# A change to a kernel

A Trainium2 kernel in Tile for eight cores. Each change is traced through the code before it is run; then its result is given, and at the end why.

## The inputs

From the reference program:

~~~python
kernel_name = 'mk_flamingo_gated_d1_seqx_r4_ec1fc5'
~~~

The reference program's inputs, by name, type and shape, before any split over the cores:

~~~text
x: bfloat16 [32, 256, 256]
ctx_1024: bfloat16 [32, 77, 256]
g_xattn: bfloat16 [1]
g_ffn: bfloat16 [1]
L0_xattn_ln_g: bfloat16 [256]
L0_xattn_ln_b: bfloat16 [256]
L0_xattn_w_in: bfloat16 [1024, 256]
L0_xattn_wp_w1: bfloat16 [128, 256]
L0_xattn_wp_b1: bfloat16 [128]
L0_xattn_wp_ln_g: bfloat16 [128]
L0_xattn_wp_ln_b: bfloat16 [128]
L0_xattn_wp_w2: bfloat16 [3, 128]
L0_xattn_wp_b2: bfloat16 [3]
L0_xattn_w_out: bfloat16 [256, 1024]
L0_xattn_b_out: bfloat16 [256]
L0_ffn_Wq: bfloat16 [256, 256]
L0_ffn_Wk: bfloat16 [256, 256]
L0_ffn_Wv: bfloat16 [256, 256]
L0_ffn_Wo: bfloat16 [256, 256]
L0_ffn_Wff: bfloat16 [256, 256]
~~~

## The kernel

This version passes the check below.

~~~python
import contextlib
import numpy as np
import concourse.bass as bass
from concourse import mybir
from concourse.libnrt import (
    PhysicalAddress,
    get_dma_mask_from_physical,
    logical_to_physical_core_id,
)
BF = mybir.dt.bfloat16
F32 = mybir.dt.float32
I32 = mybir.dt.int32
ALU = mybir.AluOpType
ACT = mybir.ActivationFunctionType
AX = mybir.AxisListType
NB = 4
M = 77
H = 8
NTOK = 8192.0
NCTX = 32.0 * 77.0
CH = ("core_a", "core_b", "hbm")
def input_shard_spec():
    return {
        "x": (CH, None, None),
        "ctx_1024": (CH, None, None),
    }
def _const_table():
    t = np.zeros((128, 400), np.float32)
    eye = np.eye(128, dtype=np.float32)
    t[:, 0:128] = eye
    t[:, 128:256] = eye - 1.0 / 128.0
    t[:, 256:384] = 1.0 - eye
    p = np.arange(128)
    odd = (p // 16) % 2
    t[:, 388] = 1.0
    t[:, 390] = (1 - odd) / 16.0
    t[:, 391] = odd / 16.0
    t[:, 392] = p % 32 == 16
    t[:, 393] = p % 32 == 0
    t[:, 394] = 1 - odd
    t[:, 395] = odd
    t[77, 387] = 1.0
    t[:, 388] = 1.0
    return t
def _send_to_rank0(tc, cc, dst_of_rank, src, sem, acquire):
    for arm in tc.SwitchCoreId([mybir.EngineType.Pool], n=256):
        rank = arm.logical % 8
        if rank == 0:
            cc.wait_inc(sem, acquire[1], acquire=[acquire[0]])
            continue
        root = logical_to_physical_core_id(
            arm.logical - rank, arm.node_id_4 & 1, trn_type="TRN2"
        )
        pa = PhysicalAddress.from_phys(root, node_id=arm.node_id_4)
        mask = get_dma_mask_from_physical(arm.pa.phys, root)
        engines = [e for e in range(16) if mask >> e & 1][:8]
        cc.remote_dma(
            dst_of_rank(rank),
            src,
            remote_sem=sem,
            pid=pa.pnc,
            routing_id=arm.pa.rid,
            dma_engine_mask=sum(1 << e for e in engines),
        )
def kernel(tc, ins, outs):
    nc = tc.nc
    V, S, G, T = nc.vector, nc.scalar, nc.gpsimd, nc.tensor
    out = outs[0]
    x, ctx = ins["x"], ins["ctx_1024"]
    table = nc.inline_tensor(_const_table(), name="ctab")
    with contextlib.ExitStack() as es:
        cp = es.enter_context(tc.sbuf_pool(name="const", bufs=1))
        wk = es.enter_context(tc.sbuf_pool(name="work", bufs=2))
        psA = es.enter_context(tc.psum_pool(name="psA", bufs=2))
        psB = es.enter_context(tc.psum_pool(name="psB", bufs=4))
        dr = es.enter_context(tc.tile_pool(name="dr", bufs=1, space=bass.MemoryType.DRAM))
        def big():
            return psA.tile([128, 1024], F32, name="big")
        def mm():
            return psB.tile([128, 512], F32, name="mm")
        def st():
            return mm()
        def q4(name, shape, dt=BF):
            return wk.tile(shape, dt, name=name, tag="q4", bufs=14)
        gat = cp.tile([128, NB, 8, 512], BF, name="gat")
        g8 = cp.tile([128, 8, 2, 260], BF, name="g8")
        cc = es.enter_context(
            tc.collective(
                replica_groups=[list(range(8))],
                shared_outs=[gat[:], g8[:]],
                sems=1 + NB,
            )
        )
        pid = nc.sync.partition_id()
        xs = cp.tile([128, NB, 2, 256], BF, name="xs")
        ctab = cp.tile([128, 400], F32, name="ctabs")
        gb = cp.tile([128, 2, 256], BF, name="gb")
        cx = cp.tile([M, NB, 256], BF, name="cx")
        nc.sync.dma_start(out=xs[:, 0:2], in_=x[0:2].rearrange("b (p j) d -> p b j d", j=2))
        nc.scalar.dma_start(out=xs[:, 2:4], in_=x[2:4].rearrange("b (p j) d -> p b j d", j=2))
        nc.sync.dma_start(out=cx[:], in_=ctx.rearrange("b m d -> m b d"))
        nc.scalar.dma_start(out=gb[:, 0, :], in_=ins["L0_xattn_ln_g"][:].partition_broadcast(128))
        nc.scalar.dma_start(out=gb[:, 1, :], in_=ins["L0_xattn_ln_b"][:].partition_broadcast(128))
        nc.sync.dma_start(out=ctab[:], in_=table[:, :])
        win = q4("win", [128, H, 256])
        nc.sync.dma_start(out=win[:], in_=ins["L0_xattn_w_in"].rearrange("(h d) k -> d h k", h=H))
        wout = q4("wout", [128, 2, 1024])
        nc.sync.dma_start(out=wout[:], in_=ins["L0_xattn_w_out"].rearrange("(o p) k -> p o k", o=2))
        gg = cp.tile([128, 2], BF, name="gg")
        G.dma_start(out=gg[:, 0:1], in_=ins["g_xattn"][:].partition_broadcast(128))
        G.dma_start(out=gg[:, 1:2], in_=ins["g_ffn"][:].partition_broadcast(128))
        w1 = cp.tile([128, 256], BF, name="w1")
        nc.sync.dma_start(out=w1[:], in_=ins["L0_xattn_wp_w1"][:, :])
        wqkv = cp.tile([128, 3, 2, 256], BF, name="wqkv")
        for i, n in enumerate(("Wq", "Wk", "Wv")):
            nc.sync.dma_start(out=wqkv[:, i], in_=ins["L0_ffn_" + n].rearrange("(k p) c -> p k c", k=2))
        wof = cp.tile([128, 2, 512], BF, name="wof")
        nc.sync.dma_start(out=wof[:, :, 0:256], in_=ins["L0_ffn_Wo"].rearrange("(k p) c -> p k c", k=2))
        wff = cp.tile([128, 2, 256], BF, name="wff")
        nc.sync.dma_start(out=wff[:], in_=ins["L0_ffn_Wff"].rearrange("(k p) c -> p k c", k=2))
        wpr = cp.tile([8, 3, 128], BF, name="wpr")
        for i, n in enumerate(("wp_b1", "wp_ln_g", "wp_ln_b")):
            nc.sync.dma_start(out=wpr[:, i], in_=ins["L0_xattn_" + n][:].partition_broadcast(8))
        w2 = cp.tile([8, 3, 128], BF, name="w2")
        nc.sync.dma_start(out=w2[:], in_=ins["L0_xattn_wp_w2"][:, :].partition_broadcast(8))
        b2 = cp.tile([8, 3], BF, name="b2")
        nc.sync.dma_start(out=b2[:], in_=ins["L0_xattn_wp_b2"][:].partition_broadcast(8))
        bo = cp.tile([128, 256], BF, name="bo")
        nc.sync.dma_start(out=bo[:], in_=ins["L0_xattn_b_out"][:].partition_broadcast(128))
        cpow = cp.tile([128, 2, 32], F32, name="cpow")
        V.memset(cpow[:, 0], -0.5)
        V.memset(cpow[:, 1], 0.5)
        ones_b = cp.tile([128, 1], BF, name="ones_b")
        V.memset(ones_b[:], 1.0)
        mean_b = cp.tile([128, 1], BF, name="mean_b")
        V.memset(mean_b[:], 1.0 / 128.0)
        ones8 = cp.tile([8, 128], F32, name="ones8")
        V.memset(ones8[:], 1.0)
        y = cp.tile([128, NB * 2, 258], BF, name="y")
        G.memset(y[:, :, 256:258], 1.0)
        pay = cp.tile([128, 2, 260], BF, name="pay")
        G.memset(pay[:], 0.0)
        tg = cp.tile([128, 2], F32, name="tg")
        def rsqrt(o, i, col=0):
            p, n = o.shape[0], o.shape[1]
            G.tensor_tensor(o, i, cpow[0:p, col, 0:n], op=ALU.pow)
        def ln_stats(xin, ntile, rows, double, tagn):
            mv = wk.tile([128, 4, 2], F32, name="mv", tag=tagn + "mv")
            bs = wk.tile([128, 4, 6], F32, name="bs", tag=tagn + "bs")
            for t in range(ntile):
                V.bn_stats(bs[0:rows, t], xin[:, t, :])
            for t in range(ntile):
                V.bn_aggr(mv[0:rows, t], bs[0:rows, t])
            rs = wk.tile([128, 4], F32, name="rs", tag=tagn + "rs")
            vv = wk.tile([128, 4], F32, name="vv", tag=tagn + "vv")
            if double:
                V.tensor_scalar(vv[0:rows, 0:ntile], mv[0:rows, 0:ntile, 1], 1.0 + 1e-5, 1e-10, op0=ALU.mult, op1=ALU.add)
            else:
                V.tensor_scalar(vv[0:rows, 0:ntile], mv[0:rows, 0:ntile, 1], 1e-5, None, op0=ALU.add)
            rsqrt(rs[0:rows, 0:ntile], vv[0:rows, 0:ntile])
            return mv, rs
        def ln_apply(o, xin, ntile, rows, mv, rs):
            for t in range(ntile):
                V.tensor_scalar(o[:, t, :], xin[:, t, :], mv[0:rows, t, 0:1], rs[0:rows, t : t + 1], op0=ALU.subtract, op1=ALU.mult)
        def ln_apply_act(o, xin, ntile, rows, mv, rs, tagn):
            nb = wk.tile([128, 4], F32, name="nb", tag=tagn + "nb")
            V.scalar_tensor_tensor(nb[0:rows, 0:ntile], mv[0:rows, 0:ntile, 0], -1.0, rs[0:rows, 0:ntile], op0=ALU.mult, op1=ALU.mult)
            for t in range(ntile):
                S.activation(o[:, t, :], xin[:, t, :], ACT.Identity, scale=rs[0:rows, t : t + 1], bias=nb[0:rows, t : t + 1])
        fill = cp.tile([128, 512], BF, name="fill")
        V.memset(fill[:], 0.0)
        def warm(p, n):
            for _ in range(n):
                T.matmul(p[:, 0:512], fill[:, 0:128], fill[:], start=True, stop=True)
        def keep(n, pool=mm):
            warm(pool(), n)
        cb = cp.tile([128, 384], BF, name="cb")
        G.tensor_copy(cb[:], ctab[:, 0:384])
        ident = cb[:, 0:128]
        tmat = cb[:, 0:256]
        offd = cb[:, 256:384]
        e77, ones_f = (ctab[:, c : c + 1] for c in (387, 388))
        qmask, qone, kmask = ([ctab[:, c + e : c + e + 1] for e in range(2)] for c in (390, 392, 394))
        S.activation(tg[:], gg[:], ACT.Tanh)
        xst = []
        for g in range(2):
            xg = xs[:, 2 * g : 2 * g + 2].rearrange("p b j d -> p (b j) d")
            xst.append((xg, ln_stats(xg, 4, 128, True, "l1")))
        wT = cp.tile([128, 2, H, 128], BF, name="wT")
        wcT = cp.tile([128, 2, H, 128], BF, name="wcT")
        wbar = cp.tile([128, 2, H], BF, name="wbar")
        def w_in_part(k, q):
            for c in range(2):
                h0 = 4 * q + 2 * c
                p = mm()
                for i in range(2):
                    T.matmul(p[:, i * 256 : i * 256 + 256], win[:, h0 + i, k * 128 : k * 128 + 128], tmat, start=True, stop=True)
                pv = p[:].rearrange("p (i c) -> p i c", i=2)
                S.copy(wT[:, k, h0 : h0 + 2], pv[:, :, 0:128])
                S.copy(wcT[:, k, h0 : h0 + 2], pv[:, :, 128:256])
        yh = [q4("yh", [128, 4, 256]) for g in range(2)]
        yc = cp.tile([M, NB, 256], BF, name="yc")
        ych = q4("ych", [M, NB, 256])
        cps = big()
        warm(cps, 16)
        def y_scale(g):
            yb = y[:, 4 * g : 4 * g + 4, 0:256]
            V.tensor_tensor(yh[g][:], yh[g][:], gb[:, 0:1, :].to_broadcast([128, 4, 256]), op=ALU.mult)
            V.tensor_tensor(yb, yh[g][:], gb[:, 1:2, :].to_broadcast([128, 4, 256]), op=ALU.add)
        def cov(g):
            for t in range(4 * g, 4 * g + 4):
                for mh in range(2):
                    T.matmul(cps[:, mh * 512 : mh * 512 + 257], y[:, t, mh * 128 : mh * 128 + 128], y[:, t, 0:257], start=(t == 0), stop=(t == 7))
        with tc.high_priority():
            ln_apply(yh[0], xst[0][0], 4, 128, *xst[0][1])
            ln_apply_act(yh[1], xst[1][0], 4, 128, *xst[1][1], "l1")
            y_scale(0)
            cov(0)
            y_scale(1)
            cov(1)
            cst = ln_stats(cx, NB, M, False, "lc")
            ln_apply_act(ych, cx, NB, M, *cst, "lc")
            V.tensor_tensor(ych[:], ych[:], gb[0:M, 0:1, :].to_broadcast([M, NB, 256]), op=ALU.mult)
            V.tensor_tensor(yc[:], ych[:], gb[0:M, 1:2, :].to_broadcast([M, NB, 256]), op=ALU.add)
            ps = st()
            for k in range(2):
                for b in range(NB):
                    T.matmul(ps[:, k : k + 1], yc[:, b, k * 128 : k * 128 + 128], ones_b[0:M], start=(b == 0), stop=(b == NB - 1))
            S.copy(pay[:, :, 0:257], cps[:].rearrange("p (a b) -> p a b", a=2)[:, :, 0:257])
            S.copy(pay[:, :, 257], ps[:, 0:2])
            inc = cc.remote_dma_broadcast_einops(
                g8[:].rearrange("p r a b -> p r (a b)"), pay[:].rearrange("p a b -> p (a b)"), remote_sem=cc.sems[0], repeat="R p f -> S p R f"
            )
            cc.wait_inc(cc.sems[0], inc, acquire=[g8[:]])
        w_in_part(0, 0)
        w_in_part(0, 1)
        w_in_part(1, 0)
        w_in_part(1, 1)
        ps = st()
        for k in range(2):
            for h in range(H):
                T.matmul(ps[:, k * 8 + h : k * 8 + h + 1], win[:, h, k * 128 : k * 128 + 128], mean_b[:], start=True, stop=True)
        S.copy(wbar[:].rearrange("p k h -> p (k h)"), ps[:, 0:16])
        def y_transposed(b):
            yT = wk.tile([128, 2, 256], BF, name="yT", bufs=4)
            p = psB.tile([128, 2, 256], BF, name="trp2", tag="mm")
            for k in range(2):
                for j in range(2):
                    T.transpose(p[:, k, j * 128 : j * 128 + 128], y[:, 2 * b + j, k * 128 : k * 128 + 128], ident)
            V.tensor_copy(yT[:], p[:])
            return yT
        yTs = [y_transposed(0), y_transposed(1)]
        ycT = cp.tile([128, 2, NB, M], BF, name="ycT")
        ycp = psB.tile([128, 2, NB, 128], BF, name="ycp", tag="mm")
        for b in range(NB):
            for k in range(2):
                T.transpose(ycp[:, k, b, 0:M], yc[:, b, k * 128 : k * 128 + 128], ident[0:M, 0:M])
        V.tensor_copy(ycT[:], ycp[:, :, :, 0:M])
        def stats_in(ps, rows, n, tagn):
            sq = wk.tile([128, 2, 32], F32, name="hsq", tag=tagn + "a")
            V.tensor_copy(sq[0:rows, :, 0:n], ps[0:rows, 0 : 2 * n].rearrange("p (a n) -> p a n", a=2))
            return sq
        def head_stats(sq, rows, n, rinv, ratio, tagn):
            nt = wk.tile([128, 3, 32], F32, name="nwt", tag=tagn + "c")
            y0, a, c = (nt[0:rows, k, 0:n] for k in range(3))
            i = sq[0:rows, 0, 0:n]
            t = wk.tile([128, 2, 32], F32, name="hst", tag=tagn + "b")
            t0, t1 = t[0:rows, 0, 0:n], t[0:rows, 1, 0:n]
            V.tensor_scalar(a.bitcast(I32), i.bitcast(I32), 1, None, op0=ALU.logical_shift_right)
            V.tensor_tensor(t0, sq[0:rows, 1, 0:n], sq[0:rows, 1, 0:n], op=ALU.mult)
            V.tensor_scalar(y0.bitcast(I32), a.bitcast(I32), -1, 0x5F3759DF, op0=ALU.mult, op1=ALU.add)
            V.scalar_tensor_tensor(t0, t0, -128.0, i, op0=ALU.mult, op1=ALU.add)
            V.scalar_tensor_tensor(a, y0, -0.5, y0, op0=ALU.mult, op1=ALU.mult)
            V.tensor_scalar(t0, t0, 1.0 / 127.0, 0.0, op0=ALU.mult, op1=ALU.max)
            V.tensor_tensor(c, a, i, op=ALU.mult)
            V.tensor_scalar(t1, t0, 1.0, None, op0=ALU.add)
            V.scalar_tensor_tensor(y0, c, 1.5, y0, op0=ALU.add, op1=ALU.mult)
            V.reciprocal(t1, t1)
            V.scalar_tensor_tensor(a, y0, -0.5, y0, op0=ALU.mult, op1=ALU.mult)
            V.tensor_scalar(t0, t0, 1.0, 2.0, op0=ALU.min, op1=ALU.mult)
            V.tensor_tensor(c, a, i, op=ALU.mult)
            V.tensor_tensor(ratio, t0, t1, op=ALU.mult)
            V.scalar_tensor_tensor(rinv, c, 1.5, y0, op0=ALU.add, op1=ALU.mult)
        fq, sqqs, mix, rqd = {}, {}, {}, {}
        def query(b, q, sq_on_act):
            if q == 0:
                fq[b] = q4("fq", [128, H, 256])
                sqqs[b] = q4("sqq", [128, H, 256])
            for c in range(2):
                h0 = q * 4 + c * 2
                f, s = fq[b][:, h0 : h0 + 2, :], sqqs[b][:, h0 : h0 + 2, :]
                p = mm()
                for i in range(2):
                    for k in range(2):
                        T.matmul(p[:, i * 256 : i * 256 + 256], wT[:, k, h0 + i], yTs[b][:, k], start=(k == 0), stop=(k == 1))
                S.copy(f.rearrange("p h n -> p (h n)"), p[:])
                V.tensor_tensor(s, f, f, op=ALU.mult)
        def query_norms(ps, b):
            c0 = (b % 2) * 16
            for j in range(2):
                for h in range(H):
                    c = c0 + h * 2 + j
                    T.matmul(ps[:, c : c + 1], sqqs[b][:, h, j * 128 : j * 128 + 128], ones_b[:], start=True, stop=True)
                for k in range(2):
                    T.matmul(ps[:, 32 + c0 : 48 + c0].rearrange("p (h j) -> p j h", j=2)[:, j], yTs[b][:, k, j * 128 : j * 128 + 128], wbar[:, k], start=(k == 0), stop=(k == 1))
        def query_stats(ps, g):
            rr = wk.tile([128, 64], BF, name="rr")
            sq = stats_in(ps, 128, 32, "hq")
            head_stats(sq, 128, 32, rr[:, 0:32], rr[:, 32:64], "hq")
            return rr
        def query_rows(rr, g):
            pt = psB.tile([64, 128], BF, name="rrp", tag="mm")
            T.transpose(pt[:], rr[:], ident)
            rT = wk.tile([64, 128], BF, name="rT")
            V.tensor_copy(rT[:], pt[:])
            d = dr.tile([64, 128], BF, name=f"rqd{g}")
            nc.sync.dma_start(out=d[:, :], in_=rT[:])
            for i in range(2):
                b = 2 * g + i
                rqd[b] = q4("rqb", [M, H, 256])
                nc.sync.dma_start(out=rqd[b][:], in_=d[16 * i : 16 * i + 16, :].flatten().rearrange("(h n) -> h n", h=H).partition_broadcast(M))
                mix[b] = q4("mix", [78, H, 256])
                nc.sync.dma_start(out=mix[b][77:78], in_=d[32 + 16 * i : 48 + 16 * i, :].flatten().rearrange("(o h n) -> o h n", o=1, h=H))
        fkT = cp.tile([128, H, NB, 78], BF, name="fkT")
        sqks = []
        def keys(hp):
            p = big()
            for i in range(2):
                for k in range(2):
                    T.matmul(p[:, i * 512 : i * 512 + NB * M], wT[:, k, 2 * hp + i], ycT[:, k].rearrange("p b m -> p (b m)"), start=(k == 0), stop=(k == 1))
            S.copy(
                fkT[:, 2 * hp : 2 * hp + 2, :, 0:M],
                p[:].rearrange("p (i c) -> p i c", i=2)[:, :, 0 : NB * M].rearrange("p i (b m) -> p i b m", b=NB),
            )
            if hp % 2 == 1:
                s = q4("sqk", [128, H // 2, NB, M])
                sl = fkT[:, 2 * hp - 2 : 2 * hp + 2, :, 0:M]
                V.tensor_tensor(s[:], sl, sl, op=ALU.mult)
                sqks.append(s)
        rkA = cp.tile([78, 32], F32, name="rkA")
        G.memset(rkA[:], 0.0)
        kr = cp.tile([M, 32], BF, name="kr")
        def key_norms():
            ps = st()
            for b in range(NB):
                for h in range(H):
                    T.matmul(ps[0:M, b * 8 + h : b * 8 + h + 1], sqks[h // 4][:, h % 4, b], ones_b[:], start=True, stop=True)
            for b in range(NB):
                for k in range(2):
                    T.matmul(ps[0:M, 32 + b * 8 : 40 + b * 8], ycT[:, k, b], wbar[:, k], start=(k == 0), stop=(k == 1))
            head_stats(stats_in(ps, M, 32, "hk"), M, 32, rkA[0:M, :], kr[:], "hk")
        def key_sums():
            ps = st()
            for k in range(2):
                for b in range(NB):
                    T.matmul(ps[:, k * 32 + b * 8 : k * 32 + b * 8 + 8], yc[:, b, k * 128 : k * 128 + 128], kr[:, b * 8 : b * 8 + 8], start=True, stop=True)
            us = cp.tile([128, 2, NB, H], BF, name="us")
            S.copy(us[:].rearrange("p k b h -> p (k b h)"), ps[:, 0:64])
            return us
        def key_rows(us):
            ps = st()
            for h in range(H):
                for k in range(2):
                    T.matmul(ps[:, h * 4 : h * 4 + 4], wT[:, k, h], us[:, k, :, h], start=(k == 0), stop=(k == 1))
            S.copy(fkT[:, :, :, 77], ps[:, 0:32].rearrange("p (h b) -> p h b", h=H))
        woT = cp.tile([128, H, 256], BF, name="woT")
        w1T = cp.tile([128, 2, 128], BF, name="w1T")
        def w_out_part(o, q):
            p = psB.tile([128, 4, 128], BF, name="trp", tag="mm")
            for i in range(4):
                h = q * 4 + i
                T.transpose(p[:, i], wout[:, o, h * 128 : h * 128 + 128], ident)
            S.copy(woT[:, q * 4 : q * 4 + 4, o * 128 : o * 128 + 128], p[:])
        def w1_part():
            p = psB.tile([128, 4, 128], BF, name="trp", tag="mm")
            for k in range(2):
                T.transpose(p[:, k], w1[:, k * 128 : k * 128 + 128], ident)
            S.copy(w1T[:], p[:, 0:2])
        def wff_part():
            wo_T = cp.tile([128, 2, 256], BF, name="wo_T")
            p = psB.tile([128, 4, 128], BF, name="trp", tag="mm")
            for r in range(2):
                for c in range(2):
                    T.transpose(p[:, c * 2 + r], wof[:, r, c * 128 : c * 128 + 128], ident)
            S.copy(wo_T[:], p[:].rearrange("p (c r) f -> p c (r f)", c=2))
            p = mm()
            for r in range(2):
                for c in range(2):
                    T.matmul(p[:, r * 256 : r * 256 + 256], wo_T[:, c, r * 128 : r * 128 + 128], wff[:, c], start=(c == 0), stop=(c == 1))
            S.copy(wof[:, :, 256:512], p[:].rearrange("p (r f) -> p r f", r=2))
        cs = cp.tile([128, 2, 260], BF, name="cs")
        qkg = cp.tile([128, 2, H], BF, name="qkg")
        h1 = cp.tile([8, 128], F32, name="h1")
        hbs = cp.tile([8, 6], F32, name="hbs")
        hmv = cp.tile([8, 4], F32, name="hmv")
        l3 = cp.tile([8, 3, 128], F32, name="l3")
        lg = cp.tile([8, 4], F32, name="lg")
        we = cp.tile([8, 8], F32, name="we")
        aw = cp.tile([8, 2], F32, name="aw")
        dA = cp.tile([8, 2, 8], F32, name="dA")
        ab = cp.tile([78, 2, 8], F32, name="ab")
        sc = cp.tile([78, NB, 8], F32, name="sc")
        pq = cp.tile([128, H], F32, name="pq")
        ss = cp.tile([8, 2], F32, name="ss")
        dec = cp.tile([8, 1], F32, name="dec")
        def covariance_sum():
            csum = big()
            for a in range(2):
                for r in range(8):
                    T.matmul(csum[:, a * 512 : a * 512 + 260], ident, g8[:, r, a], start=(r == 0), stop=(r == 7))
            S.copy(cs[:], csum[:].rearrange("p (a b) -> p a b", a=2)[:, :, 0:260])
        def global_means():
            ps = st()
            for h in range(H):
                for k in range(2):
                    T.matmul(ps[:, 2 * h : 2 + 2 * h], wT[:, k, h], cs[:, k, 256:258], start=(k == 0), stop=(k == 1))
            V.tensor_scalar(qkg[:, 0], ps[:, 0:16].rearrange("p (h c) -> p c h", c=2)[:, 0], 1.0 / NTOK, None, op0=ALU.mult)
            V.tensor_scalar(qkg[:, 1], ps[:, 0:16].rearrange("p (h c) -> p c h", c=2)[:, 1], 1.0 / NCTX, None, op0=ALU.mult)
            ps = st()
            for k in range(2):
                T.matmul(ps[0:8, 0:128], qkg[:, k], w1T[:, k], start=(k == 0), stop=(k == 1))
            V.tensor_tensor(h1[:], ps[0:8, 0:128], wpr[:, 0], op=ALU.add)
        cw = q4("cw", [128, 2, 1024])
        fm = q4("fm", [128, 2, H, 128])
        def corr_left(mh):
            p = big()
            for c in range(2):
                for k in range(2):
                    T.matmul(p[:, c * 512 : c * 512 + 512], cs[:, k, mh * 128 : mh * 128 + 128], wcT[:, k, c * 4 : c * 4 + 4].rearrange("p h d -> p (h d)"), start=(k == 0), stop=(k == 1))
            S.copy(cw[:, mh], p[:])
        def corr_right():
            p = big()
            for h in range(H):
                for k in range(2):
                    T.matmul(p[:, h * 128 : h * 128 + 128], wcT[:, k, h], cw[:, k, h * 128 : h * 128 + 128], start=(k == 0), stop=(k == 1))
            V.scalar_tensor_tensor(fm[:, 0], p[:].rearrange("p (h d) -> p h d", h=H), 1.0 / NTOK, offd.unsqueeze(1).to_broadcast([128, H, 128]), op0=ALU.mult, op1=ALU.mult)
            V.tensor_tensor(fm[:, 1], fm[:, 0], fm[:, 0], op=ALU.mult)
        def corr_norm():
            ps = st()
            for h in range(H):
                T.matmul(ps[:, h : h + 1], fm[:, 1, h], ones_b[:], start=True, stop=True)
            V.tensor_copy(pq[:], ps[:, 0:8])
            ps = st()
            T.matmul(ps[0:8, 0:1], pq[:], ones_f, start=True, stop=True)
            V.tensor_copy(ss[:, 0:1], ps[0:8, 0:1])
            rsqrt(ss[:, 1:2], ss[:, 0:1], 1)
            S.activation(dec[:], ss[:, 1:2], ACT.Exp, scale=-5.0 / 16384.0)
        def mlp_steps():
            yield V.bn_stats(hbs[:], h1[:])
            yield V.bn_aggr(hmv[:, 0:2], hbs[:])
            yield V.tensor_scalar(hmv[:, 2:3], hmv[:, 1:2], 1e-5, None, op0=ALU.add)
            rsqrt(hmv[:, 3:4], hmv[:, 2:3])
            yield
            yield V.tensor_scalar(h1[:], h1[:], hmv[:, 0:1], hmv[:, 3:4], op0=ALU.subtract, op1=ALU.mult)
            yield V.tensor_tensor(h1[:], h1[:], wpr[:, 1], op=ALU.mult)
            yield V.tensor_tensor(h1[:], h1[:], wpr[:, 2], op=ALU.add)
            yield V.scalar_tensor_tensor(l3[:], h1[:].unsqueeze(1).to_broadcast([8, 3, 128]), 0.0, w2[:], op0=ALU.max, op1=ALU.mult)
            yield V.tensor_reduce(lg[:, 0:3], l3[:], axis=AX.X, op=ALU.add)
            yield V.tensor_tensor(lg[:, 0:3], lg[:, 0:3], b2[:], op=ALU.add)
            yield V.tensor_reduce(lg[:, 3:4], lg[:, 0:3], axis=AX.X, op=ALU.max, negate=True)
            S.activation(we[:, 0:3], lg[:, 0:3], ACT.Exp, bias=lg[:, 3:4], accum_out=we[:, 3:4])
            yield
            yield V.reciprocal(we[:, 4:5], we[:, 3:4])
            yield V.tensor_tensor(we[:, 4:5], we[:, 4:5], tg[0:8, 0:1], op=ALU.mult)
        def head_scales():
            V.scalar_tensor_tensor(aw[:, 0:1], we[:, 1:2], dec[:], we[:, 0:1], op0=ALU.mult, op1=ALU.add)
            V.tensor_copy(aw[:, 1:2], we[:, 2:3])
            V.tensor_scalar(aw[:], aw[:], we[:, 4:5], None, op0=ALU.mult)
            for c in range(2):
                V.tensor_scalar(dA[:, c], ctab[0:8, 0:8], aw[:, c : c + 1], None, op0=ALU.mult)
            ps = st()
            T.matmul(ps[:, 0:16], ones8[:], dA[:].rearrange("p a b -> p (a b)"), start=True, stop=True)
            V.tensor_copy(ab[:].rearrange("p a b -> p (a b)"), ps[0:78, 0:16])
            V.tensor_tensor(sc[:], rkA[:].rearrange("p (b h) -> p b h", b=NB), ab[:, 0:1, :].to_broadcast([78, NB, 8]), op=ALU.mult)
            V.scalar_tensor_tensor(sc[:], ab[:, 1:2, :].to_broadcast([78, NB, 8]), e77[0:78], sc[:], op0=ALU.mult, op1=ALU.add)
        def similarity(b, q):
            for c in range(2):
                p = mm()
                h0 = q * 4 + c * 2
                for i in range(2):
                    T.matmul(p[0:M, i * 256 : i * 256 + 256], fkT[:, h0 + i, b, 0:M], fq[b][:, h0 + i], start=True, stop=True)
                V.tensor_tensor(mix[b][0:M, h0 : h0 + 2], p[0:M, :].rearrange("p (h n) -> p h n", h=2), rqd[b][:, h0 : h0 + 2], op=ALU.mult)
        vz = [cp.tile([128, 2, 16, 32], BF, name=f"vz{i}") for i in range(2)]
        G.tensor_scalar(bo[:], bo[:], tg[:, 0:1], None, op0=ALU.mult)
        for b in range(NB):
            G.tensor_tensor(xs[:, b], xs[:, b], bo[:].unsqueeze(1).to_broadcast([128, 2, 256]), op=ALU.add)
        for i in range(2):
            G.memset(vz[i][:], 0.0)
        w1_part()
        with tc.high_priority(400):
            covariance_sum()
            corr_left(0)
            corr_left(1)
            global_means()
            corr_right()
            corr_norm()
            for _ in mlp_steps():
                pass
        query(0, 0, False)
        query(0, 1, False)
        for hp in range(4):
            keys(hp)
        query(1, 0, True)
        query(1, 1, False)
        qn0 = mm()
        query_norms(qn0, 0)
        query_norms(qn0, 1)
        rr0 = query_stats(qn0, 0)
        query_rows(rr0, 0)
        key_norms()
        yTs.append(y_transposed(2))
        yTs.append(y_transposed(3))
        query(2, 0, True)
        query(2, 1, True)
        us = key_sums()
        with tc.high_priority(200):
            head_scales()
        query(3, 0, True)
        query(3, 1, True)
        key_rows(us)
        qn1 = mm()
        query_norms(qn1, 2)
        query_norms(qn1, 3)
        rr1 = query_stats(qn1, 1)
        query_rows(rr1, 1)
        w_out_part(0, 0)
        w_out_part(1, 0)
        w_out_part(0, 1)
        w_out_part(1, 1)
        similarity(0, 0)
        similarity(0, 1)
        similarity(1, 0)
        x1s, xls, xlTs, qTs, kTs, vvs, vws = {}, {}, {}, {}, {}, {}, {}
        def attend_values(b, q):
            if q == 0:
                vws[b] = q4("vw", [78, H, 256])
            for c in range(2):
                p = mm()
                h0 = q * 4 + c * 2
                for i in range(2):
                    T.matmul(p[0:78, i * 256 : i * 256 + 256], fkT[:, h0 + i, b], woT[:, h0 + i], start=True, stop=True)
                for i in range(2):
                    S.activation(vws[b][:, h0 + i], p[0:78, i * 256 : i * 256 + 256], ACT.Copy, scale=sc[:, b, h0 + i : h0 + i + 1])
        pos, x1st = {}, {}
        def attend_out(b, j):
            vw = vws[b]
            if j == 0:
                pos[b] = mm()
            for h in range(H):
                T.matmul(pos[b][:, j * 256 : j * 256 + 256], mix[b][:, h, j * 128 : j * 128 + 128], vw[:, h], start=(h == 0), stop=(h == H - 1))
        def residual(b):
            x1 = cp.tile([128, 2, 256], BF, name=f"x1_{b}")
            V.tensor_tensor(x1[:], pos[b][:].rearrange("p (j d) -> p j d", j=2), xs[:, b], op=ALU.add)
            x1s[b] = x1
            xls[b] = ln_stats(x1, 2, 128, False, "l2")
        def attend_norm(b):
            xl = wk.tile([128, 2, 256], BF, name="xl")
            ln_apply(xl, x1s[b], 2, 128, *xls[b])
            xlTs[b] = xl
        def attend_transposed(b):
            xl = xlTs[b]
            xlT = wk.tile([128, 2, 256], BF, name="xlT")
            p = psB.tile([128, 2, 256], BF, name="trp2", tag="mm")
            for k in range(2):
                for j in range(2):
                    T.transpose(p[:, k, j * 128 : j * 128 + 128], xl[:, j, k * 128 : k * 128 + 128], ident)
            S.copy(xlT[:], p[:])
            xlTs[b] = xlT
        prj = {}
        def project_mm(b, i):
            xlT = xlTs[b]
            p = prj[b, i] = mm()
            for m in range(2):
                for k in range(2):
                    if i < 2:
                        T.matmul(p[:, m * 256 : m * 256 + 256], wqkv[:, i, k, m * 128 : m * 128 + 128], xlT[:, k], start=(k == 0), stop=(k == 1))
                    else:
                        T.matmul(p[:, m * 256 : m * 256 + 256], xlT[:, k, m * 128 : m * 128 + 128], wqkv[:, 2, k], start=(k == 0), stop=(k == 1))
        def project_out(b, i):
            p = prj[b, i]
            if i == 2:
                vvs[b] = cp.tile([128, 2, 256], BF, name=f"vv{b}")
                S.copy(vvs[b][:].rearrange("p j n -> p (j n)"), p[:])
                return
            dst = (qTs, kTs)[i][b] = cp.tile([128, 2, 2, 256], BF, name=f"{'qk'[i]}T{b}")
            for e in range(2):
                o = dst[:, e].rearrange("p m n -> p (m n)")
                if i == 0:
                    V.tensor_scalar(o, p[:], qmask[e], qone[e], op0=ALU.mult, op1=ALU.add)
                else:
                    V.tensor_scalar(o, p[:], kmask[e], None, op0=ALU.mult)
        Es, t1s, pzs, wzs, r1s = {}, {}, {}, {}, {}
        scs = {}
        def scores(b, m, e):
            for g in range(2):
                p = scs[b, m, e, g] = big()
                for kt in range(2):
                    for ii in range(2):
                        i = 2 * g + ii
                        T.matmul(
                            p[:, ii * 512 + kt * 256 : ii * 512 + kt * 256 + 256],
                            kTs[b][32 * i : 32 * i + 32, e, m, kt * 128 : kt * 128 + 128],
                            qTs[b][32 * i : 32 * i + 32, e, m, :],
                            start=True,
                            stop=True,
                        )
        def exps(b, m, e):
            et = Es[b, m, e] = q4("E", [128, 4, 2, 256])
            for g in range(2):
                S.activation(et[:, 2 * g : 2 * g + 2].rearrange("p i k n -> p (i k n)"), scs[b, m, e, g][:], ACT.Exp)
        def fold(b, m, e):
            if e == 0:
                t1s[b, m] = wk.tile([128, 2, 8, 128], BF, name="t1")
            ev = Es[b, m, e][:].rearrange("p i k n -> p (i k) n")
            V.tensor_tensor(t1s[b, m][:, e], ev[:, :, 0:128], ev[:, :, 128:256], op=ALU.add)
        prs = {}
        def row_sums(b, m):
            t1 = t1s[b, m][:].rearrange("p e g n -> p (e g) n")
            pr = prs[b, m] = mm()
            for c in range(4):
                T.matmul(pr[:], ident, t1[:, :, c * 32 : c * 32 + 32], start=(c == 0), stop=(c == 3))
        def values(b, m):
            vzb = vz[b % 2]
            rs = wk.tile([128, 16], F32, name="rsm")
            V.tensor_reduce(rs[:], prs[b, m][:].rearrange("p (g c) -> p g c", c=32), axis=AX.X, op=ALU.add)
            rm = wk.tile([128, 2, 4, 2], F32, name="rin")
            V.reciprocal(rm[:].rearrange("p m i k -> p (m i k)"), rs[:])
            for e in range(2):
                V.tensor_tensor(
                    vzb[:, :, m * 8 : m * 8 + 8].rearrange("p k (i e) (f c) -> p k e i f c", e=2, f=2)[:, :, e, :, e, :],
                    vvs[b][:].rearrange("p k (m i e c) -> p m e k i c", m=2, i=4, e=2)[:, m, e],
                    rm[:, e].rearrange("p i k -> p k i").unsqueeze(3).to_broadcast([128, 2, 4, 16]),
                    op=ALU.mult,
                )
        def attn_out(b, m):
            vzb = vz[b % 2]
            if m == 0:
                pzs[b] = mm()
            for e in range(2):
                for kt in range(2):
                    for i in range(4):
                        T.matmul(
                            pzs[b][32 * i : 32 * i + 32, m * 256 : m * 256 + 256],
                            vzb[:, kt, m * 8 + 2 * i + e],
                            Es[b, m, e][:, i, kt],
                            start=(e == 0 and kt == 0),
                            stop=(e == 1 and kt == 1),
                        )
        zTs, pws = {}, {}
        def ffn_in(b):
            zTs[b] = wk.tile([128, 2, 256], BF, name="zT")
            V.tensor_copy(zTs[b][:].rearrange("p m n -> p (m n)"), pzs[b][:])
        def ffn_mm(b, j):
            p = pws[b, j] = mm()
            for m in range(2):
                T.matmul(p[:], zTs[b][:, m, j * 128 : j * 128 + 128], wof[:, m], start=(m == 0), stop=(m == 1))
        def ffn_norms(b, j):
            if j == 0:
                r1 = wk.tile([128, 4, 2], F32, name="r1", bufs=4)
                nsq = wk.tile([128, 2, 2], F32, name="nsq")
                r1s[b] = (r1, nsq)
                wzs[b] = wk.tile([128, 2, 256], BF, name="wz", bufs=4)
            for c in range(2):
                scr = wk.tile([128, 256], BF, name="scr")
                S.activation(scr[:], pws[b, j][:, c * 256 : c * 256 + 256], ACT.Square, accum_out=r1s[b][1][:, c, j : j + 1])
        def ffn_keep(b, j):
            V.tensor_copy(wzs[b][:, j], pws[b, j][:, 256:512])
        def ffn_scale0(b):
            r1, nsq = r1s[b]
            V.tensor_scalar(r1[:, 0], nsq[:, 0], 1e-24, None, op0=ALU.max)
            rsqrt(r1[:, 1], r1[:, 0])
        def ffn_scale(b):
            r1, nsq = r1s[b]
            V.tensor_tensor(r1[:, 2], nsq[:, 1], r1[:, 1], op=ALU.mult)
            V.tensor_tensor(r1[:, 2], r1[:, 2], r1[:, 1], op=ALU.mult)
            V.tensor_scalar(r1[:, 2], r1[:, 2], 1e-24, None, op0=ALU.max)
            rsqrt(r1[:, 3], r1[:, 2])
        def ffn_gelu(b):
            r1, _ = r1s[b]
            V.tensor_tensor(r1[:, 0], r1[:, 1], r1[:, 3], op=ALU.mult)
            x2 = x1s[b]
            for j in range(2):
                ge = wk.tile([128, 256], BF, name="ge")
                S.activation(ge[:], wzs[b][:, j], ACT.Gelu, scale=r1[:, 0, j : j + 1])
                V.scalar_tensor_tensor(x2[:, j], ge[:], tg[:, 1:2], x1s[b][:, j], op0=ALU.mult, op1=ALU.add)
        def deliver(b):
            x2 = x1s[b]
            _send_to_rank0(
                tc, cc, lambda r, b=b: gat[:, b, r], x2[:].rearrange("p j d -> p (j d)"), cc.sems[1 + b], (gat[:, b], 7 * 8)
            )
            with tc.If(pid == 0):
                nc.sync.dma_start(out=out[b].rearrange("(p j) d -> p (j d)", j=2), in_=x2[:].rearrange("p j d -> p (j d)"))
                nc.sync.dma_start(
                    out=out.rearrange("(r c) (p j) d -> c p r (j d)", c=NB, j=2)[b][:, 1:8], in_=gat[:, b, 1:8]
                )
        slots = {}
        def at(t, f, *args):
            slots.setdefault(t, []).append((f, args))
        s0 = [9, 13, 17, 21]
        p0 = [0, 2, 6, 10]
        idx = [(m, e) for m in range(2) for e in range(2)]
        for b in range(NB):
            for i, (m, e) in enumerate(idx):
                at(s0[b] + 1 + i, exps, b, m, e)
        for b in range(NB):
            t = s0[b]
            for m in range(2):
                at(t + 5 + 2 * m, values, b, m)
                at(t + 6 + 2 * m, attn_out, b, m)
                at(t + 4 + 2 * m, row_sums, b, m)
            for i, (m, e) in enumerate(idx):
                at(t + 2 + i, fold, b, m, e)
        at(0, similarity, 1, 1)
        for b in (2, 3):
            at(p0[b] - 3, similarity, b, 0)
            at(p0[b] - 2, similarity, b, 1)
        for b in range(NB):
            t = p0[b]
            at(t + 3, attend_out, b, 1)
            at(t + 2, attend_out, b, 0)
            at(t + 6, attend_transposed, b)
            for i in range(3):
                at(t + 7, project_mm, b, i)
            at(t, attend_values, b, 0)
            at(t + 1, attend_values, b, 1)
            at(t + 4, residual, b)
            at(t + 5, attend_norm, b)
            for i in range(3):
                at(t + 8, project_out, b, i)
        at(4, wff_part)
        for b in range(NB):
            t = s0[b]
            at(t + 9, ffn_in, b)
            for j in range(2):
                at(t + 10, ffn_mm, b, j)
                at(t + 11, ffn_norms, b, j)
            at(t + 11, ffn_keep, b, 0)
            at(t + 11, ffn_keep, b, 1)
            at(t + 11, ffn_scale0, b)
            at(t + 12, ffn_scale, b)
        for b in range(NB):
            for i, (m, e) in enumerate(idx):
                at(s0[b] + i, scores, b, m, e)
        for b in range(3):
            at(30, ffn_gelu, b)
            at(30, deliver, b)
        at(34, ffn_gelu, 3)
        at(34, deliver, 3)
        for t in sorted(slots):
            for f, args in slots[t]:
                f(*args)
~~~

## The check

Each version is built for the chip and then run in the instruction-level simulator with its race detector on. The run must end, and the outputs must be finite and agree with the reference within bounds. A version can fail by a data race, a semaphore race, a deadlock, NaN or inf, wrong values, a read of memory that it has not written, or a refusal by the build. The simulator fills memory that was never written with NaN and refuses most reads of bytes that still belong to an earlier tile. Tile gives a tile its slot at its first write; tiles of one tag take their slots in the order in which the code first writes them, while other ready work may be reordered; a deadlock over slots is found when the kernel is built.

## Change 1, to the kernel above

~~~diff
--- before.py
+++ after.py
@@ -614,6 +614,45 @@
             ev = Es[b, m, e][:].rearrange("p i k n -> p (i k) n")
             V.tensor_tensor(t1s[b, m][:, e], ev[:, :, 0:128], ev[:, :, 128:256], op=ALU.add)
         prs = {}
+        rsums = cp.tile([128, NB, 2, 16], F32, name="rsums")
+        good = cp.tile([128, NB], F32, name="good")
+        flags = cp.tile([1, NB], I32, name="flags")
+        def check(b0, b1):
+            n = (b1 - b0) * 32
+            rs = rsums[:, b0:b1].rearrange("p b m g -> p (b m g)")
+            ok = wk.tile([128, 3 * 32], F32, name="ok")
+            V.tensor_scalar(ok[:, 0:n], rs, 1e-30, None, op0=ALU.is_gt)
+            V.scalar_tensor_tensor(ok[:, 0:n], rs, 1e30, ok[:, 0:n], op0=ALU.is_lt, op1=ALU.mult, accum_out=good[:, b0 : b0 + 1])
+            p = mm()
+            T.matmul(p[0:1, 0:1], good[:, b0 : b0 + 1], ones_f, start=True, stop=True)
+            V.tensor_scalar(flags[:, b0 : b0 + 1], p[0:1, 0:1], 128.0 * n - 0.5, None, op0=ALU.is_lt)
+        def guarded(b0, b1):
+            engines = tuple(getattr(mybir.EngineType, e) for e in ("PE", "Activation", "DVE", "Pool"))
+            flag = nc.values_load(
+                flags[0:1, b0 : b0 + 1], engines, min_val=0, max_val=1, skip_runtime_bounds_check_because="a comparison result, only tested against zero"
+            )
+            with tc.If(flag != 0, preferred_fallthrough_block=False):
+                for b in range(b0, b1):
+                    for m in range(2):
+                        for e in range(2):
+                            scores(b, m, e)
+                            et = Es[b, m, e] = q4("E", [128, 4, 2, 256])
+                            for g in range(2):
+                                p = scs[b, m, e, g][:].rearrange("p (c n) -> p c n", n=256)
+                                nm = wk.tile([128, 4], F32, name="nm")
+                                V.tensor_reduce(nm[:], p, axis=AX.X, op=ALU.max, negate=True)
+                                for c in range(4):
+                                    k = e * 8 + g * 4 + c
+                                    S.activation(et[:, 2 * g + c // 2, c % 2], p[:, c], ACT.Exp, bias=nm[:, c : c + 1], accum_out=rsums[:, b, m, k : k + 1])
+                        values(b, m)
+                        attn_out(b, m)
+                    ffn_in(b)
+                    for j in range(2):
+                        ffn_mm(b, j)
+                        ffn_norms(b, j)
+                        ffn_keep(b, j)
+                    ffn_scale0(b)
+                    ffn_scale(b)
         def row_sums(b, m):
             t1 = t1s[b, m][:].rearrange("p e g n -> p (e g) n")
             pr = prs[b, m] = mm()
@@ -621,10 +660,11 @@
                 T.matmul(pr[:], ident, t1[:, :, c * 32 : c * 32 + 32], start=(c == 0), stop=(c == 3))
         def values(b, m):
             vzb = vz[b % 2]
-            rs = wk.tile([128, 16], F32, name="rsm")
-            V.tensor_reduce(rs[:], prs[b, m][:].rearrange("p (g c) -> p g c", c=32), axis=AX.X, op=ALU.add)
+            rs = rsums[:, b, m]
+            if (b, m) in prs:
+                V.tensor_reduce(rs, prs.pop((b, m))[:].rearrange("p (g c) -> p g c", c=32), axis=AX.X, op=ALU.add)
             rm = wk.tile([128, 2, 4, 2], F32, name="rin")
-            V.reciprocal(rm[:].rearrange("p m i k -> p (m i k)"), rs[:])
+            V.reciprocal(rm[:].rearrange("p m i k -> p (m i k)"), rs)
             for e in range(2):
                 V.tensor_tensor(
                     vzb[:, :, m * 8 : m * 8 + 8].rearrange("p k (i e) (f c) -> p k e i f c", e=2, f=2)[:, :, e, :, e, :],
@@ -655,9 +695,9 @@
             for m in range(2):
                 T.matmul(p[:], zTs[b][:, m, j * 128 : j * 128 + 128], wof[:, m], start=(m == 0), stop=(m == 1))
         def ffn_norms(b, j):
-            if j == 0:
+            if b not in r1s:
                 r1 = wk.tile([128, 4, 2], F32, name="r1", bufs=4)
-                nsq = wk.tile([128, 2, 2], F32, name="nsq")
+                nsq = wk.tile([128, 2, 2], F32, name="nsq", bufs=4)
                 r1s[b] = (r1, nsq)
                 wzs[b] = wk.tile([128, 2, 256], BF, name="wz", bufs=4)
             for c in range(2):
@@ -741,6 +781,10 @@
         for b in range(NB):
             for i, (m, e) in enumerate(idx):
                 at(s0[b] + i, scores, b, m, e)
+        at(s0[2] + 8, check, 0, 3)
+        at(s0[3] + 8, check, 3, 4)
+        at(30, guarded, 0, 3)
+        at(34, guarded, 3, 4)
         for b in range(3):
             at(30, ffn_gelu, b)
             at(30, deliver, b)
~~~

### Trace

**Step 1. The hunks.**
- Hunk 1 adds constants `rsums` [128,4,2,16] F32, `good` [128,4] F32 and `flags` [1,4] I32. It adds `check` (work tag `ok`, one `mm` bank) and `guarded`, which loads a register and opens a `tc.If` that repeats scores to `ffn_scale` (tags `big`, `mm`, `q4`, `nm`, `rin`, `zT`, `scr`).
- Hunk 2 makes `values` reduce into `rsums[:, b, m]` instead of work tile `rsm`, with `prs.pop`.
- Hunk 3 guards the allocation in `ffn_norms` by `if b not in r1s` and gives `nsq` four slots.
- Hunk 4 schedules `check` at 25 and 29, `guarded` at 30 and 34.

**Step 2. Does `check` read `rsums` only after it is written?** `values(b, m)` runs at s0[b]+5+2m. For b=0: 14, 16; b=1: 18, 20; b=2: 22, 24. `check(0, 3)` is at 17+8=25. For b=3: 26, 28; `check(3, 4)` is at 29. In the main path `(b, m) in prs` holds, since `row_sums` filled it one slot earlier (b=3: 25, 27). All 16 columns are written by the reduce, because `(g c)` with c=32 over 512 columns gives 16. The read is covered.

**Step 3. Are the count and the flag right?** For 0..3, n=96, and `ok` has 96 columns. Each good entry gives 1, so `good` is 96 per partition and the matmul sums to 12288. The threshold is 128·96−0.5=12287.5, so `is_lt` yields 0. For b=3, 4096 against 4095.5 also yields 0. One bad entry gives 12287 and flag 1. The values are integers below 2^24, exact in FP32. The `ok` rewrite reads and writes the same addresses element by element.

What if `accum_out` on `scalar_tensor_tensor` folded with something other than add? The Trainium skill describes accumulator outputs but not this call's fold. A product would give 1 per partition, 128 < 12287.5, hence flag 1 and the recomputation would run; the output would then rest on Steps 5 to 7 and not be wrong by itself.

**Step 4. Operand legality of `check`.** `good[:, b0 : b0 + 1]` as lhsT [128,1] and `ones_f` [128,1] are both F32, giving [1,1] at PSUM partition 0. The last `tensor_scalar` has one PSUM input and writes 4-byte I32 into SBUF partition 0. Columns 0 and 3 of `flags` are written; precisely those are loaded by `flags[0:1, b0 : b0 + 1]` with b0 = 0 and 3. `engines` names PE, Activation, DVE, Pool. Inside the block appear T, S, V, and G through `rsqrt`; no `nc.sync` work is inside. Every engine with work inside has the register.

**Step 5. Recomputed indices.** The main order is `(e g)` with g=(i k), eight per e. In `guarded`, i=2g+c//2 and kt=c%2, so 2i+kt=4g+c, and k=e·8+g·4+c agrees. First: e=0,g=0,c=0 gives 0. Middle: e=0,g=1,c=2 gives i=3, kt=0, k=6. Last: e=1,g=1,c=3 gives 15. In PSUM, `scores` puts (ii, kt) at ii·512+kt·256, so 256-wide chunk c=2ii+kt matches `p[:, c]`. Subtracting the row maximum is undone by using that row's own sum. Queries in `qTs` and keys in `kTs` are per-b constants, still intact, as is `vvs[b]`. `prs` has been popped, so `values` uses the new `rsums`.

**Step 6. Can tiles outside the block starve it of slots?** A tile read after the block but written before it cannot be freed in between.
- `big`, two slots: the last outer reader is `exps` for b=3 at 25. Inside, each `scores` call takes two and both are drained by ACT before the next pair.
- `mm`, four slots: `pzs[3]` is read by `ffn_in(3)` at 30, registered ahead of `guarded`; `pws[2]` ends at 28. `pws[3]` starts at 31. Inside, at most `pzs` plus two `pws` are needed at once.
- `q4`, 14 slots: the E tiles of b=3 end with `attn_out(3, 1)` at 29. Inside, two E tiles per m.
- `r1`, `nsq`, `wz`: four slots each for four blocks; `if b not in r1s` stops a second allocation, and `nsq` of 0..2 is rewritten in place.
- `zT`, two slots: this one does cross. `zTs[3]` is written at 30 and read by `ffn_mm(3, j)` at 31, after the block. The block makes three more, for b=0,1,2. The first takes the slot of the dead `zTs[2]`. Does the second need the slot of `zTs[3]`? Slots come from a free pool, and the first new tile is released after `ffn_mm(0, 1)`, inside the block, so it can use that one again, and likewise the third. One circulating slot suffices; a strict rotation would jam here, but the allocator is a free-pool one. `zTs[3]` in Python is not rebound by `guarded(0, 3)`, since b stops at 2.
- At 34, `zTs[3]` has already been read.

**Step 7. State after an untaken block.** Which names rebound inside are used later? `Es`, `scs`, `pzs`, `zTs`, `pws` for 0..2 are not read after slot 30; `ffn_gelu` reads `r1s`, `wzs` and `x1s`, all written by the main path. So a skipped block leaves no unwritten tile in use. For a taken block, `vz[b % 2]` is overwritten after `attn_out(3, 1)`; the zero positions stay untouched because `values` writes only the same strided places. `guarded(3, 4)` refills both m halves of `vz[1]` first.

**Step 8. Order and banks.** All accesses are traced tiles, so Tile puts waits between ACT's `accum_out` writes, DVE's reciprocal and the reads. DVE's max and ACT's exp read the same `big` banks; the Trainium skill's PSUM page says even two reads in one bank and quadrant collide, and Tile serializes same-bank pairs of two engines. The row tiles in `scores` write different banks, because ii·512 columns is one bank each. The collectives lie outside the block, so a flag that differs between cores strands nobody.

**Step 9. SBUF space.** With padding to 32 bytes, constants sum to about 121248 before the change. Work tiles: `q4` 14·4096=57344, statistics 1280, `yT` 4096, head statistics 3584, `rr`/`rT` 768, `xl`/`xlT` 4096, `t1` 8192, `rsm`/`rin` 256, `zT` 2048, `r1`/`nsq` 192, `wz` 4096, `scr`/`ge` 2048. That makes 88000, total 209248. Growth is 512+32+32+768+64+64−128=1344, giving 210592. The SBUF page gives about 208 KiB usable, 212992 bytes. About 2400 bytes remain, so it fits. PSUM stays at 4+4 banks.

**Step 10. Weighing.** No certain fault was found. The riskiest new access is the `zT` write in the block while `zTs[3]` is live; the free-pool release after `ffn_mm(0, 1)` inside the block closes it. Remaining doubts are that slot behaviour across a conditional, a deadlock if it differed, and the builder's acceptance of `accum_out` on that instruction. The forecast is that the version passes.

Verdict before the run: it passes the check (chance of passing: 73 in 100).

### Result

The version deadlocked.

~~~text
concourse.bass_interp.DeadlockException: Deadlock detected!
Tile zT_2034 (needed by I-1900, BassTileConditionalBlock from kernel.py::634) is waiting for a slot of tag 'zT' (without tag= or offset=, a tile's tag is its name) of pool 'work' (bufs=2); only 1 of that tag's slots is held (by zT_1892), but this control-flow block can't start until as many are free as its body uses.
If the tiles on a line above must be live at the same time, raise bufs= for their tag or give some of them another tag.
Core 0, ins I-2372, InstTensorTensor from kernel.py::720 deadlocked waiting for instruction I-2053, InstTensorTensor from kernel.py::146 to complete in instruction I-2372
Core 0, ins I-2372, InstTensorTensor from kernel.py::720 deadlocked waiting for instruction I-2057, InstTensorTensor from kernel.py::146 to complete in instruction I-2372
Core 0, ins I-2372, InstTensorTensor from kernel.py::720 deadlocked waiting for instruction I-2052, InstTensorScalarPtr from kernel.py::710 to complete in instruction I-2372
Core 0, ins I-2374, InstActivation from kernel.py::724 deadlocked waiting for instruction I-2372, InstTensorTensor from kernel.py::720 to complete in instruction I-2374
Core 0, ins I-2374, InstActivation from kernel.py::724 deadlocked waiting for instruction I-2043, InstTensorCopy from kernel.py::707 to complete in instruction I-2374
Core 0, ins I-2375, InstTensorScalarPtr from kernel.py::725 deadlocked waiting for instruction I-2374, InstActivation from kernel.py::724 to complete in instruction I-2375
Core 0, ins I-2377, InstActivation from kernel.py::724 deadlocked waiting for instruction I-2051, InstTensorCopy from kernel.py::707 to complete in instruction I-2377
Core 0, ins I-2377, InstActivation from kernel.py::724 deadlocked waiting for instruction I-2372, InstTensorTensor from kernel.py::720 to complete in instruction I-2377
[cut]
~~~

## Trying a fix

The message says that the block (I-1900, `kernel.py::634`) waits for `zT` slots: `bufs=2`, one slot held by `zT_1892`, and the block starts only when as many are free as its body uses. `ffn_in(3)` is at 21+9=30 and is registered before `at(30, guarded, 0, 3)`. Its `zTs[3]` is read by `ffn_mm(3, j)` at 31, behind the block, so the block and the release wait for each other. The body makes three `zT` tiles; reuse inside it does not let it start with one slot. `at(30, guarded, 0, 3)` set this off. The list is cut. This repair looks for a point where no shared-tag tile crosses: 29 would cross `pzs[3]`, 31 `pws[3]`; 32 follows `ffn_norms` and `ffn_keep`. More `zT` slots would spend scarce SBUF. The gelus and deliveries must follow the block.

~~~diff
--- before.py
+++ after.py
@@ -784,9 +784,9 @@
         at(s0[2] + 8, check, 0, 3)
         at(s0[3] + 8, check, 3, 4)
-        at(30, guarded, 0, 3)
+        at(32, guarded, 0, 3)
         at(34, guarded, 3, 4)
         for b in range(3):
-            at(30, ffn_gelu, b)
-            at(30, deliver, b)
+            at(32, ffn_gelu, b)
+            at(32, deliver, b)
         at(34, ffn_gelu, 3)
         at(34, deliver, 3)
~~~

At 32 the block is registered after the last readers of `zTs[3]` and both `pws[3]` banks, so `zT`, `mm`, `big` and `q4` have no tile crossing it. `r1`, `nsq` and `wz` of block 3 do cross, but the body for 0 to 2 makes none of these. The SBUF total is unchanged. The second block at 34 follows `ffn_scale(3)`. The remaining risk is a fault in the branch or register load that the deadlock hid. Chance of passing: 80 in 100.

The patched version passed the check.

The run confirms that the order at 32 builds and passes; it was not run on a chip. The patch cures the cycle and keeps the guard. It gives up the earlier place of the gelus and deliveries of blocks 0 to 2, now behind `ffn_norms(3, j)`. "no shared-tag tile crosses" is too wide: `r1`, `nsq` and `wz` tiles cross; the body makes none. A separate tag for the body's `zT` is another place, untested.

## Why change 1 failed

The rule comes from the message: a control-flow block starts only when the slots that its body needs (at most `bufs` per tag) are free or held by tiles that it uses. Tile schedules what is inside a `tc.If` as one unit, so a tile written before it and read after it holds its slot throughout, unless that read can be scheduled ahead of the block. Before the change these lines were safe because `ffn_in` and `ffn_mm` stood in no conditional block: each `zT` slot came free as the plain schedule went on.

On a chip. The build stops while the instructions are being ordered, so no program exists and nothing reaches a chip.

The trace in hindsight. Step 6 found the right tile and the right crossing: "`zTs[3]` is written at 30 and read by `ffn_mm(3, j)` at 31, after the block." It then closed the question with "One circulating slot suffices; a strict rotation would jam here, but the allocator is a free-pool one." That assumed, unchecked, that the block could start with one of the two `zT` slots free because its later tiles could reuse that slot. By the message, one free slot was fewer than the body uses. The demand had to be compared with the slots free on entry.

The step also stopped before asking whether the reader could go ahead of the block. `ffn_mm` opens `pws[b, j] = mm()`, a tag the block uses earlier in code order, so it could not be expected to slip ahead. Step 10 repeated the false closing, though it named this access as the riskiest and a deadlock among the remaining doubts. The patched version moves the block behind that reader.

To carry over. When code is placed inside a `tc.If` or another control-flow block, compare, for each tag, the slots that the tiles made in its body need (at most `bufs`) with those free when the block starts. Count as held any tile written before the block and not used in it whose last use comes after it, unless that use can be scheduled ahead of the block.
